# A change to a kernel

A Trainium2 kernel in Tile. Each change is traced through the code before it is run; then its result is given, and at the end why.

## The kernel

This version passes the check below.

~~~python
from contextlib import ExitStack
import concourse.bass as bass
import concourse.tile as tile
from concourse import mybir
from concourse.bass import ts
from concourse.masks import make_identity
from concourse._compat import with_exitstack
F32 = mybir.dt.float32
BF16 = mybir.dt.bfloat16
U16 = mybir.dt.uint16
I32 = mybir.dt.int32
AF = mybir.ActivationFunctionType
ALU = mybir.AluOpType
AX = mybir.AxisListType
PSUM = bass.MemoryType.PSUM
DRAM = bass.MemoryType.DRAM
P = 128
BIG = 3.0e38
LORA_SCALE = 32.0 / 64.0
MIX_SCALE = 32.0 / 16.0
def quantizer_tables(nc, work, const, psum, cb):
    K = cb.shape[1]
    T = K - 1
    levels = K.bit_length() - 1
    assert K == 1 << levels
    top = work.tile([P, 1], F32, name="top")
    nc.vector.tensor_reduce(top, cb, AX.X, ALU.max, apply_absolute_value=True)
    nc.vector.tensor_scalar(top, top, 1e-8, None, ALU.max)
    rtop = work.tile([P, 1], F32, name="rtop")
    nc.vector.reciprocal(rtop, top)
    nc.vector.tensor_scalar(cb, cb, rtop, None, ALU.mult)
    t = work.tile([P, T], F32, name="t")
    nc.vector.tensor_tensor(t, cb[:, 0:T], cb[:, 1:K], ALU.add)
    nc.vector.tensor_scalar(t, t, 0.5, None, ALU.mult)
    lo = work.tile([P, 1], F32, name="lo0")
    hi = work.tile([P, 1], F32, name="hi0")
    nc.vector.memset(lo, -BIG)
    nc.vector.memset(hi, BIG)
    for d in range(levels):
        n = 1 << d
        first, apart = (K >> (d + 1)) - 1, K >> d
        node = t[:, first : first + (n - 1) * apart + 1 : apart]
        lo2 = work.tile([P, n, 2], F32, name=f"lo{d + 1}")
        hi2 = work.tile([P, n, 2], F32, name=f"hi{d + 1}")
        nc.vector.tensor_copy(lo2[:, :, 0], lo)
        nc.vector.tensor_tensor(lo2[:, :, 1], lo, node, ALU.max)
        nc.vector.tensor_tensor(hi2[:, :, 0], hi, node, ALU.min)
        nc.vector.tensor_copy(hi2[:, :, 1], hi)
        lo, hi = (a.rearrange("p n c -> p (n c)") for a in (lo2, hi2))
    before = work.tile([P, T, T], F32, name="before")
    nc.gpsimd.memset(before, 0.0)
    for m in range(1, T):
        nc.gpsimd.memset(before[:, m, 0:m], 1.0)
    place = work.tile([P, T], F32, name="place")
    nc.vector.tensor_reduce(place, before, AX.X, ALU.add)
    def inner(a, n):
        return a.unsqueeze(1).to_broadcast([P, n, a.shape[1]])
    def outer(a, n):
        return a.unsqueeze(2).to_broadcast([P, a.shape[1], n])
    less = work.tile([P, T, T], F32, name="less")
    nc.vector.tensor_tensor(less, inner(t, T), outer(t, T), ALU.is_equal)
    nc.vector.tensor_tensor(before, before, less, ALU.mult)
    nc.vector.tensor_tensor(less, inner(t, T), outer(t, T), ALU.is_lt)
    nc.vector.tensor_tensor(less, less, before, ALU.add)
    rank = work.tile([P, T], F32, name="rank")
    nc.vector.tensor_reduce(rank, less, AX.X, ALU.add)
    nc.vector.tensor_tensor(less, inner(rank, T), outer(place, T), ALU.is_equal)
    nc.vector.tensor_tensor(less, less, inner(t, T), ALU.mult)
    tsort = work.tile([P, T], F32, name="tsort")
    nc.vector.tensor_reduce(tsort, less, AX.X, ALU.add)
    leaf = work.tile([P, T, K], F32, name="leaf")
    below = work.tile([P, T, K], F32, name="below")
    nc.vector.tensor_tensor(leaf, outer(tsort, K), inner(lo, T), ALU.is_ge)
    nc.vector.tensor_tensor(below, outer(tsort, K), inner(hi, T), ALU.is_lt)
    nc.vector.tensor_tensor(leaf, leaf, below, ALU.mult)
    nc.vector.tensor_tensor(leaf, leaf, inner(cb, T), ALU.mult)
    step = psum.tile([P, T], F32, name="step")
    nc.vector.tensor_reduce(step, leaf, AX.X, ALU.add)
    neg_t = const.tile([P, T], F32, name="neg_t")
    nc.vector.tensor_scalar(neg_t, tsort, -1.0, 0.0, ALU.mult, ALU.add)
    return neg_t, step
def exp_exact(nc, work, out, x):
    shape = list(x.shape)
    v = nc.vector
    v.tensor_scalar(x, x, -87.0, 88.0, ALU.max, ALU.min)
    k = work.tile(shape, F32, name="exp_k")
    half = 1.5 * 2.0**23
    v.tensor_scalar(k, x, 1.44269504088896341, half, ALU.mult, ALU.add)
    v.tensor_scalar(k, k, half, None, ALU.subtract)
    r = work.tile(shape, F32, name="exp_r")
    v.scalar_tensor_tensor(r, k, -0.693359375, x, ALU.mult, ALU.add)
    v.scalar_tensor_tensor(r, k, 2.12194440e-4, r, ALU.mult, ALU.add)
    y = work.tile(shape, F32, name="exp_y")
    v.tensor_scalar(y, r, 1.9875691500e-4, None, ALU.mult)
    for c in (1.3981999507e-3, 8.3334519073e-3, 4.1665795894e-2, 1.6666665459e-1, 5.0000001201e-1):
        v.scalar_tensor_tensor(y, y, c, r, ALU.add, ALU.mult)
    v.tensor_tensor(y, y, r, ALU.mult)
    v.tensor_tensor(y, y, r, ALU.add)
    bits = work.tile(shape, I32, name="exp_bits")
    v.tensor_scalar(bits, k, 127.0, float(1 << 23), ALU.add, ALU.mult)
    v.scalar_tensor_tensor(out, y, 1.0, bits.bitcast(F32), ALU.add, ALU.mult)
@with_exitstack
def adaln_ffn_kernel(
    ctx: ExitStack,
    tc: tile.TileContext,
    xT: bass.AP,
    codebook: bass.AP,
    weight: bass.AP,
    scale_log: bass.AP,
    lora_A: bass.AP,
    lora_B: bass.AP,
    lora_BT: bass.AP,
    wbT: bass.AP,
    bias: bass.AP,
    raT: bass.AP,
    bwT: bass.AP,
    cores: bass.AP,
    outT: bass.AP,
):
    nc = tc.nc
    D, N = xT.shape
    NS, _, NM, _ = weight.shape
    NQ = wbT.shape[0]
    OQ = wbT.shape[3]
    O = NQ * OQ
    NOB = O // P
    NI = D // P
    R = lora_A.shape[0]
    NRA = raT.shape[2]
    Q = bwT.shape[0]
    E = NRA - Q
    K = codebook.shape[0]
    T = K - 1
    TB = 512
    NTB = N // TB
    NSUB = TB // P
    F = NM * P
    const = ctx.enter_context(tc.tile_pool(name="const", bufs=1))
    big = ctx.enter_context(tc.tile_pool(name="big", bufs=NQ))
    dram = ctx.enter_context(tc.tile_pool(name="dram", bufs=1, space=DRAM))
    rac = const.tile([P, NS, NRA], F32, name="rac")
    wc_dram = [dram.tile([P, NS, OQ], F32, name=f"wc_dram{oq}") for oq in range(NQ)]
    with ExitStack() as sa:
        sa.enter_context(tc.manual_schedule())
        psum_t = sa.enter_context(tc.tile_pool(name="psum_t", bufs=1, space=PSUM))
        psum_d = sa.enter_context(tc.tile_pool(name="psum_d", bufs=1, space=PSUM))
        psum_m = sa.enter_context(tc.tile_pool(name="psum_m", bufs=3, space=PSUM))
        ca = sa.enter_context(tc.tile_pool(name="ca", bufs=1))
        scale = ca.tile([P, NS, NM], F32, name="scale")
        rscale = ca.tile([P, NS, NM], F32, name="rscale")
        wpool = sa.enter_context(tc.tile_pool(name="wpool", bufs=2))
        lora_BT_sb = ca.tile([R, NM, P], F32, name="lora_BT_sb")
        strips = {}
        def load(s):
            w = wpool.tile([P, NM, P], F32, tag="w", name=f"w_{s}")
            nc.sync.dma_start(w, weight[s])
            la = wpool.tile([R, P], F32, tag="la", name=f"la_{s}", bufs=3)
            nc.sync.dma_start(la, lora_A[:, ts(s, P)])
            strips[s] = {"w": w, "la": la}
        with tc.tile_pool(name="tables", bufs=1) as tables:
            log = tables.tile([P, NS * NM], F32, name="log")
            nc.scalar.dma_start(log, scale_log.rearrange("p s m -> p (s m)"))
            nc.scalar.dma_start(lora_BT_sb, lora_BT.rearrange("r (m p) -> r m p", p=P))
            cb = const.tile([P, K], F32, name="cb")
            nc.sync.dma_start(cb, codebook.partition_broadcast(P))
            load(0)
            load(1)
            exp_exact(nc, tables, scale.rearrange("p s m -> p (s m)"), log)
            nc.vector.reciprocal(rscale, scale)
            neg_t, step = quantizer_tables(nc, tables, const, psum_t, cb)
        apool = sa.enter_context(tc.tile_pool(name="apool", bufs=3))
        mpool = sa.enter_context(tc.tile_pool(name="mpool", bufs=2))
        spool = sa.enter_context(tc.tile_pool(name="spool", bufs=2))
        lora_B_sb = ca.tile([P, NM, R], F32, name="lora_B_sb")
        nc.sync.dma_start(lora_B_sb, lora_B.rearrange("(m p) r -> p m r", p=P))
        ra_sb = ca.tile([P, NM, NRA], F32, name="ra_sb")
        nc.sync.dma_start(ra_sb, raT)
        wb = []
        for oq in range(NQ):
            b = big.tile([P, NM, OQ], F32, tag="big", name=f"wb_{oq}")
            for h in range(2):
                m = ts(h, NM // 2)
                (nc.sync if h == 0 else nc.scalar).dma_start(b[:, m, :], wbT[oq][:, m, :])
            wb.append(b)
        def delta(s):
            d = psum_d.tile([P, NM, P], F32, tag="d", name=f"d_{s}")
            for m in range(NM):
                nc.tensor.matmul(
                    d[:, m, :], lora_BT_sb[:, m, :], strips[s]["la"], start=True, stop=True
                )
            strips[s]["d"] = d
        def normalize(s):
            w = strips[s]["w"]
            a = apool.tile([P, NM, P], F32, tag="a", name=f"a_{s}")
            nc.gpsimd.tensor_copy(a.rearrange("p m i -> p (m i)"), cb[:, 0:1].to_broadcast([P, F]))
            strips[s]["a"] = a
            nc.vector.scalar_tensor_tensor(
                w, strips[s]["d"], LORA_SCALE, w, ALU.mult, ALU.add
            )
            nc.gpsimd.tensor_tensor(
                w, w, rscale[:, s, :].unsqueeze(2).to_broadcast([P, NM, P]), ALU.mult
            )
        def quantize(s, at):
            q = strips[s]["w"].rearrange("p m i -> p (m i)")
            a = strips[s]["a"].rearrange("p m i -> p (m i)")
            for r in range(T):
                above = mpool.tile([P, F], BF16, tag="above", name=f"above_{s}_{r}")
                nc.scalar.activation(above, q, AF.Relu, bias=neg_t[:, r : r + 1])
                nc.vector.copy_predicated(
                    a, above.bitcast(U16), step[:, r : r + 1].to_broadcast([P, F])
                )
                for do in at.get(r, []):
                    do()
        def straight_through(s):
            w, a = strips[s]["w"], strips[s]["a"]
            nc.gpsimd.tensor_tensor(a, a, w, ALU.subtract)
            nc.gpsimd.tensor_tensor(a, a, w, ALU.add)
            nc.gpsimd.tensor_tensor(
                a, a, scale[:, s, :].unsqueeze(2).to_broadcast([P, NM, P]), ALU.mult
            )
        lora_c = ca.tile([R, O + NRA], F32, name="lora_c")
        def columns(oq):
            return slice(oq * OQ, (oq + 1) * OQ) if oq < NQ else slice(O, O + NRA)
        def rhs(oq, m):
            return wb[oq][:, m, :] if oq < NQ else ra_sb[:, m, :]
        def lora_columns(oq):
            c = columns(oq)
            n = c.stop - c.start
            ps = psum_m.tile([P, OQ], F32, tag="m", name=f"lc_{oq}")
            for m in range(NM):
                nc.tensor.matmul(
                    ps[:R, :n], lora_B_sb[:, m, :], rhs(oq, m), start=(m == 0), stop=(m == NM - 1)
                )
            nc.scalar.mul(lora_c[:, c], ps[:R, :n], LORA_SCALE)
        def multiply(s, oq):
            c = columns(oq)
            n = c.stop - c.start
            ps = psum_m.tile([P, OQ], F32, tag="m", name=f"m_{s}_{oq}")
            for m in range(NM):
                nc.tensor.matmul(
                    ps[:, :n], strips[s]["a"][:, m, :], rhs(oq, m), start=(m == 0), stop=False
                )
            nc.tensor.matmul(ps[:, :n], strips[s]["la"], lora_c[:, c], start=False, stop=True)
            strips[s][oq] = ps
        def keep(s, oq):
            ps = strips[s][oq]
            if oq == NQ:
                nc.scalar.copy(rac[:, s, :], ps[:, :NRA])
                return
            out = spool.tile([P, OQ], F32, tag="out", name=f"out_{s}_{oq}")
            nc.scalar.copy(out, ps)
            nc.sync.dma_start(wc_dram[oq][:, s, :], out)
        order = [NQ] + list(range(NQ))
        delta(0)
        normalize(0)
        for s in range(NS):
            at = {}
            def behind(r, f, *args):
                at.setdefault(r, []).append(lambda: f(*args))
            if s + 1 < NS:
                if s > 0:
                    load(s + 1)
                delta(s + 1)
                behind(14, normalize, s + 1)
            if s > 0:
                for k, oq in enumerate(order):
                    behind(6 * k, multiply, s - 1, oq)
                    if k < NQ:
                        behind(min(6 * k + 13, T - 1), keep, s - 1, oq)
                if s > 1:
                    behind(6, keep, s - 2, order[NQ])
            elif s == 0:
                for k in range(NQ + 1):
                    behind(26 + k, lora_columns, k)
            quantize(s, at)
            straight_through(s)
        keep(NS - 2, order[NQ])
        for oq in order:
            multiply(NS - 1, oq)
            keep(NS - 1, oq)
    xpool = ctx.enter_context(tc.tile_pool(name="xpool", bufs=2))
    cbp = ctx.enter_context(tc.tile_pool(name="cbp", bufs=1))
    sp = ctx.enter_context(tc.tile_pool(name="sp", bufs=1))
    op = ctx.enter_context(tc.tile_pool(name="op", bufs=3))
    ps_o = ctx.enter_context(tc.tile_pool(name="ps_o", bufs=4, space=PSUM))
    ps_r = ctx.enter_context(tc.tile_pool(name="ps_r", bufs=1, space=PSUM))
    xTr = xT.rearrange("(c p) t -> p c t", p=P)
    blocks = {}
    def load_x(tb):
        xt = xpool.tile([P, NI, TB], F32, tag="x", name=f"x_{tb}")
        for h in range(4):
            c = ts(h, NI // 4)
            nc.sync.dma_start(xt[:, c, :], xTr[:, c, ts(tb, TB)])
        blocks[tb] = {"x": xt}
    ident = cbp.tile([P, P], F32, name="ident")
    make_identity(nc, ident)
    bias_sb = cbp.tile([P, NOB], F32, name="bias_sb")
    cores_sb = cbp.tile([P, NQ, P // NQ], F32, name="cores_sb")
    nc.gpsimd.memset(cores_sb, 0.0)
    for oq in range(NQ):
        nc.scalar.dma_start(cores_sb[:, oq, 0:Q], cores)
    nc.scalar.dma_start(bias_sb, bias)
    load_x(0)
    wc = []
    for oq in range(NQ):
        b = big.tile([P, NS, OQ], F32, tag="big", name=f"wc_{oq}")
        for h in range(2):
            c = ts(h, OQ // 2)
            nc.scalar.dma_start(b[:, :, c], wc_dram[oq][:, :, c])
        wc.append(b)
    G = P // NQ
    bw_sb = cbp.tile([P, OQ], F32, name="bw_sb")
    for oq in range(NQ):
        nc.scalar.dma_start(bw_sb[oq * G : oq * G + Q, :], bwT[:, ts(oq, OQ)])
    def route(tb):
        xt = blocks[tb]["x"]
        ps = ps_r.tile([P, NSUB, NRA], F32, tag="ra", name=f"ra_{tb}")
        for j in range(NSUB):
            for i in range(NI):
                nc.tensor.matmul(
                    ps[:, j, :], xt[:, i, ts(j, P)], rac[:, i, :], start=(i == 0), stop=(i == NI - 1)
                )
        ra = sp.tile([P, NSUB, NRA], F32, tag="ra_sb", name=f"ra_sb_{tb}")
        nc.vector.tensor_copy(ra, ps)
        logits = ra[:, :, Q:NRA]
        stat = sp.tile([P, NSUB], F32, tag="stat", name=f"stat_{tb}")
        nc.vector.tensor_reduce(stat, logits, AX.X, ALU.max)
        e = sp.tile([P, NSUB, E], F32, tag="e", name=f"e_{tb}")
        nc.vector.tensor_tensor(
            e, logits, stat.unsqueeze(2).to_broadcast([P, NSUB, E]), ALU.subtract
        )
        nc.scalar.activation(e, e, AF.Exp)
        total = sp.tile([P, NSUB], F32, tag="total", name=f"total_{tb}")
        nc.vector.tensor_reduce(total, e, AX.X, ALU.add)
        nc.vector.reciprocal(total, total)
        nc.vector.tensor_tensor(e, e, total.unsqueeze(2).to_broadcast([P, NSUB, E]), ALU.mult)
        z = sp.tile([P, NSUB, E, Q], F32, tag="z", name=f"z_{tb}")
        for j in range(NSUB):
            nc.vector.tensor_tensor(
                z[:, j],
                e[:, j, :].unsqueeze(2).to_broadcast([P, E, Q]),
                ra[:, j, 0:Q].unsqueeze(1).to_broadcast([P, E, Q]),
                ALU.mult,
            )
        blocks[tb]["z"] = z
    def mix_transpose(tb):
        z = blocks[tb]["z"]
        zt_ps = ps_r.tile([P, TB], F32, tag="zt", name=f"zt_ps_{tb}")
        for j in range(NSUB):
            nc.tensor.transpose(zt_ps[:, ts(j, P)], z[:, j].rearrange("p e r -> p (e r)"), ident)
        zt = z.rearrange("p j e r -> p (j e r)")
        nc.vector.tensor_copy(zt, zt_ps)
        blocks[tb]["zt"] = zt
    def mix(tb):
        mx_ps = ps_r.tile([P, TB], F32, tag="mx", name=f"mx_ps_{tb}")
        nc.tensor.matmul(
            mx_ps, cores_sb.rearrange("p g q -> p (g q)"), blocks[tb]["zt"], start=True, stop=True
        )
        mx = sp.tile([P, TB], F32, tag="mx_sb", name=f"mx_{tb}")
        nc.scalar.mul(mx, mx_ps, MIX_SCALE)
        blocks[tb]["mx"] = mx
    def output(tb, ob):
        xt = blocks[tb]["x"]
        oq, c = ob * P // OQ, ts(ob % (OQ // P), P)
        ps = ps_o.tile([P, TB], F32, tag="o", name=f"o_{tb}_{ob}")
        for i in range(NI):
            nc.tensor.matmul(ps, wc[oq][:, i, c], xt[:, i, :], start=(i == 0), stop=False)
            if ob == 0 and i == NI // 2:
                mix(tb)
        g = slice(oq * G, oq * G + Q)
        nc.tensor.matmul(ps, bw_sb[g, c], blocks[tb]["mx"][g, :], start=False, stop=True)
        o = op.tile([P, TB], F32, tag="o_sb", name=f"o_sb_{tb}_{ob}")
        nc.vector.scalar_tensor_tensor(
            o, ps, bias_sb[:, ob : ob + 1], xt[:, ob, :], ALU.add, ALU.add
        )
        nc.sync.dma_start(outT[ts(ob, P), ts(tb, TB)], o)
    route(0)
    for tb in range(NTB):
        mix_transpose(tb)
        if tb + 1 < NTB:
            load_x(tb + 1)
        for ob in range(NOB):
            if tb + 1 < NTB and ob == NOB - 2:
                route(tb + 1)
            output(tb, ob)
def _layouts(
    x, condB_codebook, L0_cond_weight, L0_cond_scale_log, L0_cond_lora_A, L0_cond_lora_B,
    L0_ffn_W_base, L0_ffn_b_base, L0_ffn_A_w, L0_ffn_B_w, L0_ffn_router_w, L0_ffn_cores,
):
    import numpy as np
    a = {k: np.asarray(v) for k, v in locals().items() if k != "np"}
    O, D = a["L0_cond_weight"].shape
    nm, ns, oq = O // P, D // P, 512
    ra = np.concatenate([a["L0_ffn_A_w"], a["L0_ffn_router_w"]], axis=0)
    return {
        "xT": a["x"].reshape(-1, D).T,
        "codebook": a["condB_codebook"],
        "weight": a["L0_cond_weight"].reshape(nm, P, ns, P).transpose(2, 1, 0, 3),
        "scale_log": a["L0_cond_scale_log"].reshape(nm, P, ns).transpose(1, 2, 0),
        "lora_A": a["L0_cond_lora_A"],
        "lora_B": a["L0_cond_lora_B"],
        "lora_BT": a["L0_cond_lora_B"].T,
        "wbT": a["L0_ffn_W_base"].T.reshape(nm, P, -1, oq).transpose(2, 1, 0, 3),
        "bias": a["L0_ffn_b_base"].reshape(-1, P).T,
        "raT": ra.T.reshape(nm, P, -1).transpose(1, 0, 2),
        "bwT": a["L0_ffn_B_w"].T,
        "cores": a["L0_ffn_cores"].reshape(-1, a["L0_ffn_cores"].shape[2]),
    }
def kernel(**inputs):
    import numpy as np
    import concourse.bacc as bacc
    from concourse.bass_utils import run_bass_kernel_spmd
    shape = np.asarray(inputs["x"]).shape
    nc = bacc.Bacc("TRN2", target_bir_lowering=False, num_devices=1)
    arrays, args = {}, []
    for name, v in _layouts(**inputs).items():
        v = np.ascontiguousarray(v)
        arrays[f"in_{name}"] = v
        args.append(
            nc.dram_tensor(f"in_{name}", v.shape, mybir.dt.from_np(v.dtype), kind="ExternalInput").ap()
        )
    n, d = shape[0] * shape[1], shape[2]
    args.append(nc.dram_tensor("outT", (d, n), F32, kind="ExternalOutput").ap())
    with tile.TileContext(nc) as tc:
        adaln_ffn_kernel(tc, *args)
    r = run_bass_kernel_spmd(nc, [arrays], core_ids=[0])
    return np.ascontiguousarray(r.results[0]["outT"].T).reshape(shape)
~~~

## The check

Each version is built for the chip and then run in the instruction-level simulator with its race detector on. The run must end, and the outputs must be finite and agree with the reference within bounds. A version can fail by a data race, a semaphore race, a deadlock, NaN or inf, wrong values, a read of memory that it has not written, or a refusal by the build. The simulator fills memory that was never written with NaN and refuses most reads of bytes that still belong to an earlier tile. Tile gives a tile its slot at its first write; tiles of one tag take their slots in the order in which the code first writes them, while other ready work may be reordered; a deadlock over slots is found when the kernel is built. The race detector takes semaphore waits and drains, with what follows from them, as order. Queue order serves between TensorE's matmuls and transposes, except in the row-tile case below; on another engine it does not order a compute instruction's write after an earlier compute instruction's read, whatever the distance. It also counts as data races, when nothing orders them, two engines on one PSUM bank and 32-partition quadrant, reads included; two matmuls from different row tiles of one tiling mode into one bank and quadrant; and two Pool instructions in which different Q7 cores both read or both write the same 16 partitions, the cores being counted from each operand's start partition. A wait on an engine's compute instruction covers its earlier compute instructions. Most reads of SBUF or PSUM bytes last written under another tensor's name are refused, padding included.

## Change 1, to the kernel above

~~~diff
--- before.py
+++ after.py
@@ -131,17 +131,21 @@
     E = NRA - Q
     K = codebook.shape[0]
     T = K - 1
-    TB = 512
-    NTB = N // TB
-    NSUB = TB // P
     F = NM * P
+    RP = 32
+    TG = 1024
+    HT = TG // 2
+    QT = TG // 4
+    NG = N // TG
+    NSUB = TG // P
     const = ctx.enter_context(tc.tile_pool(name="const", bufs=1))
-    big = ctx.enter_context(tc.tile_pool(name="big", bufs=NQ))
     dram = ctx.enter_context(tc.tile_pool(name="dram", bufs=1, space=DRAM))
-    rac = const.tile([P, NS, NRA], F32, name="rac")
+    rac = const.tile([P, NS, RP], F32, name="rac")
+    nc.gpsimd.memset(rac, 0.0)
     wc_dram = [dram.tile([P, NS, OQ], F32, name=f"wc_dram{oq}") for oq in range(NQ)]
     with ExitStack() as sa:
         sa.enter_context(tc.manual_schedule())
+        big = sa.enter_context(tc.tile_pool(name="big", bufs=NQ))
         psum_t = sa.enter_context(tc.tile_pool(name="psum_t", bufs=1, space=PSUM))
         psum_d = sa.enter_context(tc.tile_pool(name="psum_d", bufs=1, space=PSUM))
         psum_m = sa.enter_context(tc.tile_pool(name="psum_m", bufs=3, space=PSUM))
@@ -245,7 +249,7 @@
         def keep(s, oq):
             ps = strips[s][oq]
             if oq == NQ:
-                nc.scalar.copy(rac[:, s, :], ps[:, :NRA])
+                nc.scalar.copy(rac[:, s, 0:NRA], ps[:, :NRA])
                 return
             out = spool.tile([P, OQ], F32, tag="out", name=f"out_{s}_{oq}")
             nc.scalar.copy(out, ps)
@@ -278,63 +282,233 @@
         for oq in order:
             multiply(NS - 1, oq)
             keep(NS - 1, oq)
-    xpool = ctx.enter_context(tc.tile_pool(name="xpool", bufs=2))
+    OUTER = [1, 5, 6, 2, 3, 7, 4]
+    INNER = [1, 6, 2, 5, 7, 3, 4]
+    slot = {m: i for i, m in enumerate(OUTER)}
+    SPARE = len(OUTER)
+    NK = NS // 4
+    HB = NK * 2
+    s_dram = dram.tile([7, 7, P, NK, OQ], F32, name="s_dram")
+    with ExitStack() as sc:
+        sc.enter_context(tc.manual_schedule())
+        yp = sc.enter_context(tc.tile_pool(name="yp", bufs=1))
+        zp = sc.enter_context(tc.tile_pool(name="zp", bufs=1))
+        queues = [nc.sync, nc.scalar]
+        for g in range(NK):
+            y = yp.tile([P, 8, 2, 2, OQ], F32, tag="y", name=f"y_{g}")
+            for n, (k, ph, ih) in enumerate(
+                [(slot[4], 1, 1), (SPARE, 1, 0), (slot[1], 0, 0), (slot[2], 0, 1)]
+            ):
+                for b in range(2):
+                    s = (2 * ih + b) * NK + g
+                    for a in range(2):
+                        queues[(a + b) % 2].dma_start(y[:, k, b, a, :], wc_dram[2 * ph + a][:, s, :])
+            flat = y.rearrange("p k b a o -> p k (b a o)")
+            def w(m):
+                return flat[:, SPARE if m == 0 else slot[m], :]
+            nc.vector.tensor_tensor(w(5), w(0), w(4), ALU.add)
+            nc.vector.tensor_tensor(w(6), w(5), w(1), ALU.subtract)
+            nc.gpsimd.tensor_tensor(w(7), w(1), w(0), ALU.subtract)
+            nc.vector.tensor_tensor(w(3), w(2), w(6), ALU.subtract)
+            w11, w21, w12, w22 = (y[:, 0:7, b, a, :] for b in range(2) for a in range(2))
+            z = {m: zp.tile([P, 7, OQ], F32, tag=f"z{m}", name=f"z{m}_{g}") for m in (5, 6, 7, 3)}
+            nc.vector.tensor_tensor(z[5], w21, w22, ALU.add)
+            nc.vector.tensor_tensor(z[6], z[5], w11, ALU.subtract)
+            nc.gpsimd.tensor_tensor(z[7], w11, w21, ALU.subtract)
+            nc.vector.tensor_tensor(z[3], w12, z[6], ALU.subtract)
+            z |= {1: w11, 2: w12, 4: w22}
+            for n, m in enumerate((1, 2, 4, 5, 6, 3, 7)):
+                for k in range(7):
+                    queues[(n + k) % 2].dma_start(s_dram[k, m - 1, :, g, :], z[m][:, k, :])
+    ctx.enter_context(tc.manual_schedule())
     cbp = ctx.enter_context(tc.tile_pool(name="cbp", bufs=1))
-    sp = ctx.enter_context(tc.tile_pool(name="sp", bufs=1))
-    op = ctx.enter_context(tc.tile_pool(name="op", bufs=3))
-    ps_o = ctx.enter_context(tc.tile_pool(name="ps_o", bufs=4, space=PSUM))
-    ps_r = ctx.enter_context(tc.tile_pool(name="ps_r", bufs=1, space=PSUM))
-    xTr = xT.rearrange("(c p) t -> p c t", p=P)
-    blocks = {}
-    def load_x(tb):
-        xt = xpool.tile([P, NI, TB], F32, tag="x", name=f"x_{tb}")
-        for h in range(4):
-            c = ts(h, NI // 4)
-            nc.sync.dma_start(xt[:, c, :], xTr[:, c, ts(tb, TB)])
-        blocks[tb] = {"x": xt}
+    xp = ctx.enter_context(tc.tile_pool(name="xp", bufs=1))
+    tp = ctx.enter_context(tc.tile_pool(name="tp", bufs=1))
+    stp = ctx.enter_context(tc.tile_pool(name="stp", bufs=3))
+    mp = ctx.enter_context(tc.tile_pool(name="mp", bufs=1))
+    up = ctx.enter_context(tc.tile_pool(name="up", bufs=1))
+    cp = ctx.enter_context(tc.tile_pool(name="cp", bufs=3))
+    xrp = ctx.enter_context(tc.tile_pool(name="xrp", bufs=2))
+    rp = ctx.enter_context(tc.tile_pool(name="rp", bufs=1))
+    ps_z = ctx.enter_context(tc.tile_pool(name="ps_z", bufs=3, space=PSUM))
+    ps_m = ctx.enter_context(tc.tile_pool(name="ps_m", bufs=2, space=PSUM))
     ident = cbp.tile([P, P], F32, name="ident")
     make_identity(nc, ident)
-    bias_sb = cbp.tile([P, NOB], F32, name="bias_sb")
-    cores_sb = cbp.tile([P, NQ, P // NQ], F32, name="cores_sb")
+    ones = cbp.tile([P, 1], F32, name="ones")
+    nc.vector.tensor_reduce(ones, ident[:, Q : P : RP], AX.X, ALU.add)
+    stack = cbp.tile([P, 2, RP], F32, name="stack")
+    for h in range(2):
+        nc.vector.tensor_tensor(
+            stack[:, h], ident[:, 64 * h : 64 * h + RP], ident[:, 64 * h + RP : 64 * h + 64], ALU.add
+        )
+    cores_sb = cbp.tile([P, 4, RP], F32, name="cores_sb")
     nc.gpsimd.memset(cores_sb, 0.0)
-    for oq in range(NQ):
-        nc.scalar.dma_start(cores_sb[:, oq, 0:Q], cores)
-    nc.scalar.dma_start(bias_sb, bias)
-    load_x(0)
-    wc = []
-    for oq in range(NQ):
-        b = big.tile([P, NS, OQ], F32, tag="big", name=f"wc_{oq}")
+    bw_sb = cbp.tile([P, NOB // 4, P], F32, name="bw_sb")
+    for j in range(4):
+        nc.scalar.dma_start(cores_sb[:, j, 0:Q], cores)
+        for rows, what in ((slice(RP * j, RP * j + Q), bwT), (slice(RP * j + Q, RP * j + Q + 1), bias)):
+            nc.scalar.dma_start(bw_sb[rows], what.rearrange("q (n j p) -> q j n p", j=4, p=P)[:, j])
+    xTr = xT.rearrange("(c p) t -> p c t", p=P)
+    outr = outT.rearrange("(c p) t -> p c t", p=P)
+    state = {}
+    live = {}
+    def load_x(tag, g, ih, th):
+        x = xp.tile([P, HB, HT], F32, tag=tag, name=f"{tag}_{g}_{ih}{th}")
         for h in range(2):
-            c = ts(h, OQ // 2)
-            nc.scalar.dma_start(b[:, :, c], wc_dram[oq][:, :, c])
-        wc.append(b)
-    G = P // NQ
-    bw_sb = cbp.tile([P, OQ], F32, name="bw_sb")
-    for oq in range(NQ):
-        nc.scalar.dma_start(bw_sb[oq * G : oq * G + Q, :], bwT[:, ts(oq, OQ)])
-    def route(tb):
-        xt = blocks[tb]["x"]
-        ps = ps_r.tile([P, NSUB, NRA], F32, tag="ra", name=f"ra_{tb}")
-        for j in range(NSUB):
-            for i in range(NI):
+            c = ts(h, HB // 2)
+            nc.sync.dma_start(x[:, c], xTr[:, ts(2 * ih + h, HB // 2), ts(2 * g + th, HT)])
+        live[tag] = x
+    def load_s(n):
+        k, m = OUTER[n // 7 % 7], INNER[n % 7]
+        s = stp.tile([P, NK, OQ], F32, tag="s", name=f"s_{n}")
+        nc.sync.dma_start(s, s_dram[slot[k], m - 1])
+        state["s", n] = s
+    def blk(x, a, b):
+        return x[:, a * NK : (a + 1) * NK, b * QT : (b + 1) * QT]
+    def outer(out, in0, in1, piece):
+        c = ts(piece, HB // 4)
+        nc.vector.tensor_tensor(live[out][:, c], live[in0][:, c], live[in1][:, c], ALU.subtract)
+    OPERAND = {1: "xA", 5: "xB", 6: "xC", 2: "xA", 3: "xB", 7: "xA", 4: "xC"}
+    def inner(n, t):
+        x = live[OPERAND[OUTER[n % 7]]]
+        out = tp.tile([P, NK, QT], F32, tag=f"t{t}", name=f"t{t}_{n}")
+        state["t", n, t] = out
+        in0, in1 = {
+            1: lambda: (blk(x, 0, 1), blk(x, 0, 0)),
+            2: lambda: (blk(x, 1, 1), state["t", n, 1]),
+            3: lambda: (blk(x, 1, 1), blk(x, 0, 1)),
+            4: lambda: (state["t", n, 2], blk(x, 1, 0)),
+        }[t]()
+        nc.vector.tensor_tensor(out, in0, in1, ALU.subtract)
+    def product(n):
+        o, m = n // 7, INNER[n % 7]
+        x = live[OPERAND[OUTER[o % 7]]]
+        rhs = {1: (0, 0), 2: (1, 0), 3: (1, 1)}.get(m)
+        rhs = blk(x, *rhs) if rhs else state["t", o, {4: 4, 5: 1, 6: 2, 7: 3}[m]]
+        s = state["s", n]
+        more = m in (2, 3)
+        key = {1: "a", 2: "a", 6: "b", 5: "c", 3: "c", 7: "d", 4: "e"}[m]
+        if not more:
+            state["z", o, key] = ps_z.tile([P, NK, QT], F32, tag="z", name=f"z_{n}")
+        z = state["z", o, key]
+        per = 512 // QT
+        for c in range(NK):
+            for k in range(NK):
                 nc.tensor.matmul(
-                    ps[:, j, :], xt[:, i, ts(j, P)], rac[:, i, :], start=(i == 0), stop=(i == NI - 1)
+                    z[:, c, :],
+                    s[:, k, ts(c, P)],
+                    rhs[:, k, :],
+                    start=not more and k == 0 and c % per == 0,
+                    stop=k == NK - 1 and c % per == per - 1,
+                    skip_group_check=True,
                 )
-        ra = sp.tile([P, NSUB, NRA], F32, tag="ra_sb", name=f"ra_sb_{tb}")
-        nc.vector.tensor_copy(ra, ps)
-        logits = ra[:, :, Q:NRA]
-        stat = sp.tile([P, NSUB], F32, tag="stat", name=f"stat_{tb}")
-        nc.vector.tensor_reduce(stat, logits, AX.X, ALU.max)
-        e = sp.tile([P, NSUB, E], F32, tag="e", name=f"e_{tb}")
-        nc.vector.tensor_tensor(
-            e, logits, stat.unsqueeze(2).to_broadcast([P, NSUB, E]), ALU.subtract
-        )
+    def bufs(g):
+        return {t: state.get((t, g)) for t in ("M1", "M5", "U2", "C12")}
+    def new(t, g):
+        state[t, g] = mp.tile([P, HB, HT], F32, tag=t, name=f"{t}_{g}")
+        return state[t, g]
+    def temp(t, o):
+        state[t, o] = up.tile([P, NK, QT], F32, tag=t, name=f"{t}_{o}")
+        return state[t, o]
+    def block(g, o, a, b, ps, how):
+        kind = OUTER[o % 7]
+        add = ALU.subtract if kind == 4 else ALU.add
+        t = {1: "M1", 5: "M5", 6: "U2", 2: "M1", 3: "C12", 7: "U2", 4: "U2"}[kind]
+        dst = blk(state[t, g], a, b)
+        if kind in (1, 5):
+            nc.scalar.copy(dst, ps) if how is None else how(dst)
+        elif kind == 6:
+            m1 = blk(state["M1", g], a, b)
+            if how is None:
+                nc.vector.tensor_tensor(dst, ps, m1, ALU.add)
+            else:
+                how(dst)
+                nc.gpsimd.tensor_tensor(dst, dst, m1, ALU.add)
+        elif how is None:
+            nc.vector.tensor_tensor(dst, dst, ps, add)
+        else:
+            c = cp.tile([P, NK, QT], F32, tag="c", name=f"c_{o}_{a}{b}")
+            how(c)
+            nc.gpsimd.tensor_tensor(dst, dst, c, add)
+    def after(n):
+        o, m = n // 7, INNER[n % 7]
+        g = o // 7
+        z = {k: state.get(("z", o, k)) for k in "abcde"}
+        if m == 1:
+            if OUTER[o % 7] in (1, 5, 6):
+                new({1: "M1", 5: "M5", 6: "U2"}[OUTER[o % 7]], g)
+            nc.scalar.copy(temp("m1", o), z["a"])
+        elif m == 6:
+            nc.vector.tensor_tensor(temp("u2", o), z["b"], state["m1", o], ALU.add)
+        elif m == 2:
+            block(g, o, 0, 0, z["a"], None)
+        elif m == 5:
+            nc.scalar.copy(temp("m5", o), z["c"])
+        elif m == 7:
+            nc.vector.tensor_tensor(temp("u3", o), z["d"], state["u2", o], ALU.add)
+            block(
+                g, o, 1, 1, None,
+                lambda d: nc.gpsimd.tensor_tensor(d, state["u3", o], state["m5", o], ALU.add),
+            )
+        elif m == 3:
+            block(
+                g, o, 0, 1, None,
+                lambda d: nc.vector.tensor_tensor(d, z["c"], state["u2", o], ALU.add),
+            )
+        elif m == 4:
+            block(
+                g, o, 1, 0, None,
+                lambda d: nc.vector.tensor_tensor(d, state["u3", o], z["e"], ALU.subtract),
+            )
+    def join(t, g, parts):
+        u = state["U2", g]
+        m5 = state["M5", g]
+        out = new("C12", g) if t == "C12" else m5
+        for a in range(2):
+            for b in range(2):
+                nc.gpsimd.tensor_tensor(blk(out, a, b), blk(u, a, b), blk(m5, a, b), ALU.add)
+    def route(g, tag, ih, th):
+        if (ih, th) == (0, 0):
+            state["acc", g] = ps_m.tile([P, HT], F32, tag="m", name=f"acc_{g}")
+        acc = state["acc", g]
+        first, last = (ih == 0), (ih == 1)
+        for c in range(HB):
+            q = slice(RP * (2 * th + c % 2), RP * (2 * th + c % 2 + 1))
+            nc.tensor.matmul(
+                acc[q, :],
+                rac[:, HB * ih + c, :],
+                live[tag][:, c, :],
+                start=first and c < 2,
+                stop=last and c >= HB - 2,
+                tile_position=(0, q.start),
+                skip_group_check=True,
+            )
+    def route_out(g):
+        accs = rp.tile([P, HT], F32, tag="accs", name=f"accs_{g}")
+        nc.scalar.copy(accs, state["acc", g])
+        state["accs", g] = accs
+    def logits(g):
+        ps = ps_m.tile([P, 4, 2, RP], F32, tag="m", name=f"ra_{g}")
+        for j in range(4):
+            nc.tensor.matmul(
+                ps[:, j], state["accs", g][:, ts(j, P)], stack, start=True, stop=True
+            )
+        state["ra", g] = ps
+    def softmax(g):
+        ra = rp.tile([P, NSUB, NRA], F32, tag="ra", name=f"ra_sb_{g}")
+        for h in range(2):
+            nc.vector.tensor_copy(ra[:, 4 * h : 4 * h + 4, :], state["ra", g][:, :, h, 0:NRA])
+        lg = ra[:, :, Q:NRA]
+        stat = rp.tile([P, NSUB], F32, tag="stat", name=f"stat_{g}")
+        nc.vector.tensor_reduce(stat, lg, AX.X, ALU.max)
+        e = rp.tile([P, NSUB, E], F32, tag="e", name=f"e_{g}")
+        nc.vector.tensor_tensor(e, lg, stat.unsqueeze(2).to_broadcast([P, NSUB, E]), ALU.subtract)
         nc.scalar.activation(e, e, AF.Exp)
-        total = sp.tile([P, NSUB], F32, tag="total", name=f"total_{tb}")
+        total = rp.tile([P, NSUB], F32, tag="total", name=f"total_{g}")
         nc.vector.tensor_reduce(total, e, AX.X, ALU.add)
         nc.vector.reciprocal(total, total)
         nc.vector.tensor_tensor(e, e, total.unsqueeze(2).to_broadcast([P, NSUB, E]), ALU.mult)
-        z = sp.tile([P, NSUB, E, Q], F32, tag="z", name=f"z_{tb}")
+        z = rp.tile([P, NSUB, E, Q], F32, tag="zt", name=f"zt_{g}")
         for j in range(NSUB):
             nc.vector.tensor_tensor(
                 z[:, j],
@@ -342,47 +516,105 @@
                 ra[:, j, 0:Q].unsqueeze(1).to_broadcast([P, E, Q]),
                 ALU.mult,
             )
-        blocks[tb]["z"] = z
-    def mix_transpose(tb):
-        z = blocks[tb]["z"]
-        zt_ps = ps_r.tile([P, TB], F32, tag="zt", name=f"zt_ps_{tb}")
-        for j in range(NSUB):
-            nc.tensor.transpose(zt_ps[:, ts(j, P)], z[:, j].rearrange("p e r -> p (e r)"), ident)
-        zt = z.rearrange("p j e r -> p (j e r)")
-        nc.vector.tensor_copy(zt, zt_ps)
-        blocks[tb]["zt"] = zt
-    def mix(tb):
-        mx_ps = ps_r.tile([P, TB], F32, tag="mx", name=f"mx_ps_{tb}")
-        nc.tensor.matmul(
-            mx_ps, cores_sb.rearrange("p g q -> p (g q)"), blocks[tb]["zt"], start=True, stop=True
+        state["zt", g] = z.rearrange("p j e r -> p j (e r)")
+    def flip(g, h):
+        z = state["zt", g]
+        ps = ps_m.tile([P, HT], F32, tag="m", name=f"zt_ps_{g}_{h}")
+        for j in range(4):
+            nc.tensor.transpose(ps[:, ts(j, P)], z[:, 4 * h + j, :], ident)
+        nc.scalar.copy(z[:, 4 * h : 4 * h + 4, :].rearrange("p j c -> p (j c)"), ps)
+    def mix(g, h):
+        if h == 0:
+            state["mx", g] = rp.tile([P, TG], F32, tag="mx", name=f"mx_{g}")
+        ps = ps_m.tile([P, HT], F32, tag="m", name=f"mx_ps_{g}_{h}")
+        zt = state["zt", g][:, 4 * h : 4 * h + 4, :].rearrange("p j c -> p (j c)")
+        nc.tensor.matmul(ps, cores_sb.rearrange("p g q -> p (g q)"), zt, start=True, stop=True)
+        nc.scalar.activation(
+            state["mx", g][:, ts(h, HT)], ps, AF.Identity, bias=ones, scale=MIX_SCALE
         )
-        mx = sp.tile([P, TB], F32, tag="mx_sb", name=f"mx_{tb}")
-        nc.scalar.mul(mx, mx_ps, MIX_SCALE)
-        blocks[tb]["mx"] = mx
-    def output(tb, ob):
-        xt = blocks[tb]["x"]
-        oq, c = ob * P // OQ, ts(ob % (OQ // P), P)
-        ps = ps_o.tile([P, TB], F32, tag="o", name=f"o_{tb}_{ob}")
-        for i in range(NI):
-            nc.tensor.matmul(ps, wc[oq][:, i, c], xt[:, i, :], start=(i == 0), stop=False)
-            if ob == 0 and i == NI // 2:
-                mix(tb)
-        g = slice(oq * G, oq * G + Q)
-        nc.tensor.matmul(ps, bw_sb[g, c], blocks[tb]["mx"][g, :], start=False, stop=True)
-        o = op.tile([P, TB], F32, tag="o_sb", name=f"o_sb_{tb}_{ob}")
-        nc.vector.scalar_tensor_tensor(
-            o, ps, bias_sb[:, ob : ob + 1], xt[:, ob, :], ALU.add, ALU.add
-        )
-        nc.sync.dma_start(outT[ts(ob, P), ts(tb, TB)], o)
-    route(0)
-    for tb in range(NTB):
-        mix_transpose(tb)
-        if tb + 1 < NTB:
-            load_x(tb + 1)
-        for ob in range(NOB):
-            if tb + 1 < NTB and ob == NOB - 2:
-                route(tb + 1)
-            output(tb, ob)
+    def rest(t, g, ph, th, pair):
+        out = state[t, g]
+        c = slice(2 * pair, 2 * pair + 2)
+        for d in range(2):
+            ob = HB * ph + 2 * pair + d
+            j = ob % 4
+            ps = ps_m.tile([P, HT], F32, tag="m", name=f"r_{t}_{g}_{pair}{d}")
+            nc.tensor.matmul(
+                ps,
+                bw_sb[RP * j : RP * j + Q + 1, ob // 4, :],
+                state["mx", g][RP * j : RP * j + Q + 1, ts(th, HT)],
+                start=True,
+                stop=True,
+            )
+            state["r", d] = ps
+        for d in range(2):
+            o = out[:, 2 * pair + d, :]
+            nc.vector.tensor_tensor(o, o, state["r", d], ALU.add)
+        nc.gpsimd.tensor_tensor(out[:, c], out[:, c], state["xr", t, pair], ALU.add)
+    def load_r(t, g, ph, th, pair):
+        xr = xrp.tile([P, 2, HT], F32, tag="xr", name=f"xr_{t}_{g}_{pair}")
+        nc.sync.dma_start(xr, xTr[:, HB * ph + 2 * pair : HB * ph + 2 * pair + 2, ts(2 * g + th, HT)])
+        state["xr", t, pair] = xr
+    def store(t, g, ph, th, pair):
+        c = HB * ph + 2 * pair
+        nc.sync.dma_start(outr[:, c : c + 2, ts(2 * g + th, HT)], state[t, g][:, 2 * pair : 2 * pair + 2])
+    early, late = {}, {}
+    def at(where, n, f, *args):
+        where.setdefault(n, []).append((f, args))
+    at(early, 0, lambda g: (route(g, "xA", 0, 0), route(g, "xB", 0, 1)))
+    at(early, 1, lambda g: load_x("xC", g, 1, 1))
+    at(early, 4, lambda g: route(g, "xC", 1, 1))
+    at(early, 8, lambda g: load_x("xA", g, 1, 0))
+    at(early, 11, lambda g: route(g, "xA", 1, 0))
+    at(early, 15, lambda g: load_x("xB", g, 1, 1))
+    at(early, 29, lambda g: load_x("xA", g, 0, 1))
+    at(early, 43, lambda g: g + 1 < NG and (load_x("xA", g + 1, 0, 0), load_x("xB", g + 1, 0, 1)))
+    for i in range(4):
+        at(late, 1 + i, lambda g, i: outer("xB", "xB", "xA", i), i)
+        at(late, 8 + i, lambda g, i: outer("xC", "xC", "xB", i), i)
+        at(late, 22 + i, lambda g, i: outer("xC", "xC", "xA", i), i)
+        at(late, 30 + i, lambda g, i: outer("xA", "xB", "xA", i), i)
+    at(late, 11, route_out)
+    at(late, 12, logits)
+    at(late, 12, softmax)
+    at(late, 15, lambda g: (flip(g, 0), flip(g, 1)))
+    at(late, 17, lambda g: (mix(g, 0), mix(g, 1)))
+    at(late, 22, lambda g: join("C12", g, None))
+    at(late, 43, lambda g: join("C22", g, None))
+    for t, n, ph, th in (("M1", 29, 0, 0), ("C12", 36, 0, 1), ("M5", 44, 1, 1), ("U2", 50, 1, 0)):
+        for pair in range(4):
+            at(late, n + pair - 1, lambda g, *a: load_r(a[0], g, *a[1:]), t, ph, th, pair)
+            at(late, n + pair, lambda g, *a: rest(a[0], g, *a[1:]), t, ph, th, pair)
+            at(late, n + pair + 2, lambda g, *a: store(a[0], g, *a[1:]), t, ph, th, pair)
+    NP = 49
+    total = NP * NG
+    load_x("xA", 0, 0, 0)
+    load_x("xB", 0, 0, 1)
+    for n in range(3):
+        load_s(n)
+    for t in (1, 2):
+        inner(0, t)
+    def do(where, n):
+        for g in range(NG):
+            for f, args in where.get(n - NP * g, []):
+                f(g, *args)
+    for n in range(total + 8):
+        do(early, n)
+        o, j = n // 7, n % 7
+        if n < total:
+            product(n)
+        do(late, n)
+        if o < total // 7:
+            if j == 0:
+                inner(o, 3)
+            if j == 2:
+                inner(o, 4)
+            if j in (5, 6) and o + 1 < total // 7:
+                inner(o + 1, j - 4)
+        if n + 3 < total and n < total:
+            load_s(n + 3)
+        if 1 <= n <= total:
+            after(n - 1)
 def _layouts(
     x, condB_codebook, L0_cond_weight, L0_cond_scale_log, L0_cond_lora_A, L0_cond_lora_B,
     L0_ffn_W_base, L0_ffn_b_base, L0_ffn_A_w, L0_ffn_B_w, L0_ffn_router_w, L0_ffn_cores,
@@ -401,7 +633,7 @@
         "lora_B": a["L0_cond_lora_B"],
         "lora_BT": a["L0_cond_lora_B"].T,
         "wbT": a["L0_ffn_W_base"].T.reshape(nm, P, -1, oq).transpose(2, 1, 0, 3),
-        "bias": a["L0_ffn_b_base"].reshape(-1, P).T,
+        "bias": a["L0_ffn_b_base"].reshape(1, -1),
         "raT": ra.T.reshape(nm, P, -1).transpose(1, 0, 2),
         "bwT": a["L0_ffn_B_w"].T,
         "cores": a["L0_ffn_cores"].reshape(-1, a["L0_ffn_cores"].shape[2]),
~~~

### Trace

1. The diff in order, with sizes read off the code (OQ=512, NQ=4, NS=NM=16, Q=16, E=8, NRA=24, R=64; 26+k with k≤4 suggests T=31).
 - Constants: TG=1024, HT=512, QT=256, NSUB=8. `rac` becomes [P,16,32] with a Pool memset. `big` moves into `sa`.
 - `keep` writes `rac[:, s, 0:NRA]`.
 - New phase `sc`: tags y, z5, z6, z7, z3 and DRAM `s_dram`[7,7,P,4,512].
 - New main phase under manual schedule: `ones`, `stack`, `cores_sb`, `bw_sb`; tags xA/xB/xC, t1-t4, s, M1/M5/U2/C12, c, xr, and the rp tags; PSUM `ps_z` (3) and `ps_m` (2).
 - `flip`, `mix`, `rest`, stores and the event tables `early`/`late`.
 - `bias` becomes [1, O].

2. SBUF, first phase: big 131072, ca 24160, wpool 17920, apool 24576, mpool 8192, spool 4096, const 2048+128+124. The sum is 212316 against about 208 KiB. `rac` adds only 512, and the sum fits by about 500.

3. SBUF, main phase: xp 49152, tp 16384, stp 24576, mp 65536, up 16384, cp 12288, xrp 8192 give 192512. rp is 2048+768+32+256+32+4096+4096 = 11328, cbp 512+4+256+512+2048 = 3332, const 2300. Total 209472, with about 3,300 left. Phase `sc` needs 65536+57344. PSUM: a z tile is 4096 bytes, two banks, times 3 = 6 banks, plus 2 for m = 8. Fits.

4. Is the weight transform right? Slots are 1→0, 5→1, 6→2, 2→3, 3→4, 7→5, 4→6, spare 7. Loads fill 6 (A22), 7 (A21), 0 (A11), 3 (A12). Then w5=A21+A22, w6=w5-A11, w7=A11-A21, w3=A12-w6: Winograd's S1, S2, S3, S4. All of slots 0-6 are written before `y[:, 0:7, b, a, :]` is read. The inner level repeats the form with a as output half and b as input half. For g=0..3 the loops over 7 m and 7 k cover all of `s_dram`. Tag y has one slot: g=1 waits for the g=0 stores, which precede it on both queues.

5. Operand life over one group, n=0..48. xA=B11 serves n 0-6. At late 1-4 xB=B12-B11, first read by `inner` at n=5. xC=B22 is loaded at 1 and routed at 4; at late 8-11 it becomes B22-T1, first read at 12. xA=B21 is loaded at 8 and used for 21-27. xB=B22 is reloaded at 15. At late 22-25 xC=T2-B21, after kind 6 ended at 20. xA=B12 is loaded at 29 and becomes B22-B12 at 30-33; `inner(5,1)` runs at 33 after `do(late, 33)`. The next group's loads at 43 follow the last xA read at 40. Each operand is ready when first read.

6. Inner products: t1 = B12-B11, t2 = B22-t1, t3 = B22-B12, t4 = t2-B21, paired with m=5, 6, 7, 4. Key a holds P1, copied to m1 by `after` at j=1, then P2 accumulates at j=2. Key c holds P5, copied at j=4, then P3 at j=5. Results: 00=P1+P2, 01=u2+P5+P3, 10=u3-P4, 11=u3+P5, as required.

7. Does `start=not more and k == 0 and c % per == 0` lose a partial sum? per=2, so c=0 starts bank 0 and c=2 bank 1. The PSUM page of the Trainium skill says the start clears the whole bank's bits and a later group's matmul overwrites where the bit is clear. c=1 therefore overwrites its own columns correctly, and m=2 or 3 adds. z slots: at most a with b, a with c, c with d, c with e, or e with the next a; three suffice.

8. Outer joins. M1=P1, M5=P5, U2=P6+M1. C12=U2+M5 at late 22, after kind 6's last `after` at 21. Kind 7 ends at 42; C22=U2+M5 at 43; kind 4 subtracts from U2 first at 45. `rest` starts at 29 (kind 2 finished at 28), 36 (35), 44 (43) and 50 (49). The last U2 store is at 55 = total+6 for the final group, inside range(total+8). The next M1 write is after 34, the last M1 store.

9. Route: quadrants 32*(2th+c%2), each started by c=0 or 1 of ih=0. A zero region is bank × quadrant, so the four groups are independent. Column tiles differ, but the row tile is the same, which the skill's PSUM page permits. All 32 rows of each are written because `rac` is zero padded. `stack` sums rows c and 32+c per half. `ones` is 1 at rows 16, 48, 80, 112, where the core columns are zero, so `mx` row 32j+16 is 1 and meets the bias row of `bw_sb`. Rows 17-31 of each `bw_sb` group are never read.

10. `ps_m` has two slots. Does `rest` hang while acc is open? With NG>1, acc of group 1 lives from n=49 to 60, and U2's `rest` at n=50-53 writes two m tiles before either add. d=0 takes the free slot; the d=1 matmul must wait for a slot. The add for d=0 needs only the d=0 matmul, and nothing before it on VectorE needs d=1. Slots come from a free pool at first write, so d=1 can take d=0's slot after that add. It closes provided the manual schedule keeps order per engine rather than over the whole program; the lines of `manual_schedule` are not printed. That leaves a residual risk. The two row tiles then sharing one bank are separated by the add.

11. Engine rules: every Pool operand is SBUF, starting at partition 0. Each VectorE instruction has at most one PSUM input (`dst, ps`; `z["c"]` with u2). `rest` contracts 17 rows at 0/32/64/96 into its own PSUM tile for each d. Pool order and scalar copies are Tile's dependencies.

12. Other single-slot tags: t1 is rewritten at j=5 after its last use at j=3; t2 at j=6 after j=2; u2, u3, m1, m5 likewise. `load_s(n+3)` follows `product(n)` with three slots. xr has two slots and pair+1 loads after `rest(pair)`.

13. Weighing: the arithmetic, lives and space close. The riskiest new access is the second `rest` matmul with acc holding a slot; `nc.vector.tensor_tensor(o, o, state["r", d], ALU.add)` for d=0 frees it without needing d=1. A pass is the forecast, with a slot deadlock as the main alternative.

Verdict before the run: it passes the check (chance of passing: 73 in 100).

### Result

The version passed the check.

## Why change 1 passed

A near version failed with a data race:

~~~text
PsumBankConflict: PSUM bank conflict (core 0): PE WRITE(ra_0_4648) and the earlier PE WRITE(ra_0_4648) both use PSUM bank 7, partitions 0-31, and nothing orders them: the earlier instruction is PE instruction #1940 and engine PE is only synchronized with PE instructions through #1904. PSUM collision: two Tensor Engine matmuls from different row tiles (stationary operands at SBUF partitions 0 and 64, tiling mode 64x128) write the same PSUM bank quadrant (partitions 0-127 and 0-127) without ordering. The PE array runs different row tiles of one tiling mode concurrently; on trn2 this is NRT error 1004 (PSUM_COLLISION) at 4 or more fp32 columns per matmul and silently wrong sums at 1-2 columns.
[cut]
~~~

From that version to this one (the hunks that bear on the fault; one other is left out):

~~~diff
--- before.py
+++ after.py
@@ -337,6 +337,9 @@
     ones = cbp.tile([P, 1], F32, name="ones")
     nc.vector.tensor_reduce(ones, ident[:, Q : P : RP], AX.X, ALU.add)
-    stack = cbp.tile([P, RP], F32, name="stack")
-    nc.vector.tensor_reduce(stack, ident.rearrange("p (j c) -> p c j", c=RP), AX.X, ALU.add)
+    stack = cbp.tile([P, 2, RP], F32, name="stack")
+    for h in range(2):
+        nc.vector.tensor_tensor(
+            stack[:, h], ident[:, 64 * h : 64 * h + RP], ident[:, 64 * h + RP : 64 * h + 64], ALU.add
+        )
     cores_sb = cbp.tile([P, 4, RP], F32, name="cores_sb")
     nc.gpsimd.memset(cores_sb, 0.0)
@@ -486,15 +489,14 @@
         state["accs", g] = accs
     def logits(g):
-        ps = ps_m.tile([P, NSUB, RP], F32, tag="m", name=f"ra_{g}")
-        for j in range(NSUB):
-            h = slice(64 * (j // 4), 64 * (j // 4 + 1))
+        ps = ps_m.tile([P, 4, 2, RP], F32, tag="m", name=f"ra_{g}")
+        for j in range(4):
             nc.tensor.matmul(
-                ps[:, j, :], state["accs", g][h, ts(j % 4, P)], stack[h, :], start=(j == 0), stop=(j == NSUB - 1),
-                skip_group_check=True,
+                ps[:, j], state["accs", g][:, ts(j, P)], stack, start=True, stop=True
             )
         state["ra", g] = ps
     def softmax(g):
         ra = rp.tile([P, NSUB, NRA], F32, tag="ra", name=f"ra_sb_{g}")
-        nc.vector.tensor_copy(ra, state["ra", g][:, :, 0:NRA])
+        for h in range(2):
+            nc.vector.tensor_copy(ra[:, 4 * h : 4 * h + 4, :], state["ra", g][:, :, h, 0:NRA])
         lg = ra[:, :, Q:NRA]
         stat = rp.tile([P, NSUB], F32, tag="stat", name=f"stat_{g}")
~~~

The place that could most easily have broken is `logits`, which puts all eight 128-token groups of `ra` into one PSUM bank.

The near version split the contraction into halves, `h = slice(64 * (j // 4), 64 * (j // 4 + 1))`. Its stationary operands therefore started at SBUF partitions 0 and 64: two row tiles in 64x128 mode, writing one bank. The message names exactly this: two PE writes to `ra_0_4648` on bank 7, unordered, "stationary operands at SBUF partitions 0 and 64". The TensorE queue does not order different row tiles of one tiling mode. The message and the Trainium skill's PSUM page agree on that rule, and the page makes it an error on the chip too.

This version contracts all 128 rows, `state["accs", g][:, ts(j, P)], stack`, so only one row tile is used. The halves move into columns: `stack[:, h]` adds two 32-column slices of `ident`, so it is zero in the other half's rows. Four matmuls of 64 columns fill 256 fp32 columns, 1024 bytes, half a bank. Each has `start=True`, which clears bits and not data, and nothing accumulates afterwards. `softmax` reads half h through `state["ra", g][:, :, h, 0:NRA]`, which matches that layout.

The trace in hindsight. Steps 5 to 8 carry the forecast for data lives and values, and the recounted sums (212316, 209472) hold. Step 9 describes `stack` but never asks which row tiles the `logits` matmuls use, so the risk that broke the near version went untested there; step 10 tests row tiles for `rest` only. Step 1 infers sizes such as T=31, and step 10 leans on the unprinted `manual_schedule`. The pass settles the build and slot doubt for this input; whether a second group existed to hold `acc` open beside `rest` is not shown, because N is not printed.

To carry over. When matmuls contracting different partition ranges write one PSUM bank and quadrant, check each operand's start partition for row tiles, since TensorE queue order does not separate different row tiles of one tiling mode; contracting all 128 rows with zeros in the unused half keeps one row tile.
